# A change to a kernel

A Trainium2 kernel in raw Bass. Each change is traced through the code before it is run; then its result is given, and at the end why.

## The inputs

From the reference program:

~~~python
kernel_name = 'mk_xattn_ffn_d1_seqx_r4_268c5f'
~~~

The reference program's inputs, by name, type and shape:

~~~text
x: float32 [2, 1024, 256]
ctx_1024: float32 [2, 77, 256]
mask_BxSxS2_bk1: bool [2, 1024, 77]
L0_xattn_Wq: float32 [256, 1024]
L0_xattn_Wk: float32 [256, 1024]
L0_xattn_Wv: float32 [256, 1024]
L0_xattn_Wo: float32 [1024, 256]
L0_xattn_bo: float32 [256]
L0_ffn_w1: float32 [8, 704, 256]
L0_ffn_w2: float32 [8, 256, 704]
L0_ffn_w3: float32 [8, 704, 256]
L0_ffn_new_w1: float32 [1, 704, 256]
L0_ffn_new_w2: float32 [1, 256, 704]
L0_ffn_new_w3: float32 [1, 704, 256]
L0_ffn_gate_weight: float32 [8, 256]
L0_ffn_new_gate_weight: float32 [1, 256]
L0_ffn_gate_bias: float32 [1]
~~~

## The kernel

This version passes the check below. Parts that the changes do not touch are left out, as marked.

~~~python
from contextlib import ExitStack
import numpy as np
import concourse.bass as bass
from concourse import mybir
F32, F16, BF16 = mybir.dt.float32, mybir.dt.float16, mybir.dt.bfloat16
I32, U32, U8 = mybir.dt.int32, mybir.dt.uint32, mybir.dt.uint8
ALU = mybir.AluOpType
ACT = mybir.ActivationFunctionType
AX = mybir.AxisListType
P = 128
B, N, D = 2, 1024, 256
T = B * N
J = 77
HEADS, DH = 16, 64
# ... lines 15 to 26 left out
NT = T // P
# ... lines 28 to 34 left out
K1 = 11
NF1 = 2 * K1 - 8
# ... lines 37 to 46 left out
def at_least(eng, sem, n):
    if n > 0:
        eng.wait_ge(sem, n)
def build(nc, x, ctxT, mask, wq, wk, wv, wo, bo, wt, gate, gbias, consts, out):
    with ExitStack() as ctx:
# ... lines 52 to 71 left out
        eps = sb("eps", [P, 1], F32)
# ... lines 73 to 107 left out
        vhot1, o = lview(o, [2 * K1, P], F16)
        ueq1, o = lview(o, [2, K1, NF1], F16)
# ... lines 110 to 128 left out
        mx, o = view(work, o, [2, HEADS], F32)
# ... lines 130 to 181 left out
        x_all = w_all[:, 0:NT * D * 2].bitcast(F32).rearrange("p (i d) -> p i d", d=D)
        R = {}
        o = ROUTE
        for name, shape, dt in [
            ("oh", [2, NT, E9], F32), ("s16a", [K1 + 1, E9], BF16), ("s16b", [NT + 1, E9], BF16), ("cnt", [E9], F32),
            ("cnti", [E9], I32), ("ntl", [E9], F32), ("cmul", [E9, E9], F32), ("cin", [E9], F32), ("cex", [E9], F32),
            ("lim", [E9], F32), ("first", [E9], F32), ("g128", [E9], F32), ("slot", [NT, E9], F32), ("far", [NT, E9], F32),
            ("sel", [2, NT, E9], F32), ("sgm", [2, NT], F32), ("wsum", [NT], F32), ("wrec", [NT], F32),
            ("cwv", [2, NT], F32), ("sl", [2, NT], F32), ("sli", [2, NT], I32), ("pi", [2, NT], I32), ("ti", [2, NT], I32),
            ("pf", [2, NT], F16), ("tf", [2, NT], F16), ("val", [2, 2, NT], F16), ("pad", [NF2], F32), ("cws", [NF2], F32),
            ("ef", [NF2], F32), ("u1", [2, K1, 3, NF1], F16),
        ]:
            if name == "sel":
                assert o <= ROUTE_MID, (o, ROUTE_MID)
            if name == "slot":
                R["ecmp"], _ = view(work, o, [NF2, E9], F32)
            if name == "u1":
                R["ueq2"], o2 = view(work, o, [2, NT, NF2], F16)
            R[name], o = view(work, o, shape, dt)
            o = (o + 3) // 4 * 4
        assert max(o, o2) <= ROUTE_END, (o, o2, ROUTE_END)
        con_in, bc_in, ctx_in, wv_in, mask_in = (sem(n) for n in ("con_in", "bc_in", "ctx_in", "wv_in", "mask_in"))
        wk_in, wq_in, wo_in, xall_in = sems("wk_in", 2), sems("wq_in", 4), sems("wo_in", 2), sems("xall_in", 3)
        setup = sem("setup")
        cpy = sem("cpy")
        mask_ok = sem("mask_ok")
        stats1, stat1_ok, rstd1 = sem("stats1"), sem("stat1_ok"), sem("rstd1")
        vz_ok, kv_mm, k_ok = (sem(n) for n in ("vz_ok", "kv_mm", "k_ok"))
        v_half = sems("v_half", 2)
        a_mm, a_hi_ok, a_lo_ok = sem("a_mm"), sem("a_hi_ok"), sem("a_lo_ok")
        b_mm, b_hi_ok, b_lo_ok = sem("b_mm"), sem("b_hi_ok"), sem("b_lo_ok")
        w_in = sems("w_in", SLOTS)
        w_sc_ok, w_hi_ok, w_lo_ok = sem("w_sc_ok"), sem("w_hi_ok"), sem("w_lo_ok")
        x_in, xr_in = sems("x_in", 2), sems("xr_in", 2)
        x1_out, xn2_out, xn2_late = sems("x1_out", 2), sems("xn2_out", 2), sems("xn2_late", 2)
        xn_ok, xt_mm, xh_ok, xl_ok, sc_mm = (sem(n) for n in ("xn_ok", "xt_mm", "xh_ok", "xl_ok", "sc_mm"))
        max_ok, sub_ok, exp_ok, sum_ok, rec_ok, norm_ok = (sem(n) for n in (
            "max_ok", "sub_ok", "exp_ok", "sum_ok", "rec_ok", "norm_ok"))
        pt_mm, ph_ok, pl_ok, out_mm, xb_ok, x1_ok = (sem(n) for n in ("pt_mm", "ph_ok", "pl_ok", "out_mm", "xb_ok", "x1_ok"))
        st_ok, mv_ok, ve_ok, rstd_ok, xn2_ok = (sem(n) for n in ("st_ok", "mv_ok", "ve_ok", "rstd_ok", "xn2_ok"))
        xn2t_mm, xn2t_ok, gate_mm, lg_ok = (sem(n) for n in ("xn2t_mm", "xn2t_ok", "gate_mm", "lg_ok"))
        rt = sem("rt")
        cut_ok, max8_ok = sem("cut_ok"), sem("max8_ok")
        x0_mm, x0h_ok, x0l_ok = sem("x0_mm"), sem("x0h_ok"), sem("x0l_ok")
        s16_ok, rank_mm, top_ok, sig_ok, v1_ok, u1_ok, v2_ok, map_mm, idx_ok, eid_ok, tab_ok = (sem(n) for n in (
            "s16_ok", "rank_mm", "top_ok", "sig_ok", "v1_ok", "u1_ok", "v2_ok", "map_mm", "idx_ok", "eid_ok", "tab_ok"))
        zero_ok, zero_out = sem("zero_ok"), sem("zero_out")
        g_in, s_out = sems("g_in", 2), sems("s_out", 2)
        fxh_ok, fxl_ok, w13_mm, silu_ok, h_ok = (sem(n) for n in (
            "fxh_ok", "fxl_ok", "w13_mm", "silu_ok", "h_ok"))
        hh_ok, hl_ok, w2_mm, y_ok = (sem(n) for n in ("hh_ok", "hl_ok", "w2_mm", "y_ok"))
        xt_in, ht_in = sems("xt_in", 2), sems("ht_in", 2)
        xv = x.rearrange("(i p) d -> i p d", p=P)
        LAG_OUT, LAG_X1, LAG_XN2, LAG_G = 2, 3, 4, 5
        A_FIRST, A_LAST, W_STEP = -2, NT + LAG_G, 2
        W_PRE = 4
        WARM, WARM_IDS, WARM_OUT = 40, 30, 16
        def on(s, lag):
            return 0 <= s - lag < NT
        def cap(n):
            return min(n, NT)
        F_FIRST, F_LAST = -3, NF + 5
        Y_BANKS = (7, 4)
        def onf(s, lag):
            return 0 <= s - lag < NF
        def turned(eng, t):
            n = t // 2 + (t % 2)
            if t >= 0 and n > 0:
                eng.wait_ge(xt_in[t % 2], 16 * n)
        W_LAST = W_STEP + 2 * EARLY - W_PRE // 2
        def on_w(n):
            return W_STEP <= n < W_LAST
        def w_at(n):
            return W_PRE + 2 * (n - W_STEP)
        def w_place(c):
            if c < W_PRE:
                return 4 * EARLY - W_PRE + c
            return c - W_PRE if c < 4 * EARLY else c
        def w_chunk(c, plane):
            q = w_place(c)
            off = (q // 4) * 2 * WC + plane * WC + (q % 4) * QC
            return w_all[:, off:off + QC]
        def stored(eng, i):
            if i < 0:
                return
            if i < K1:
                eng.wait_ge(xn2_out[i % 2], 16 * (i // 2 + 1))
            else:
                eng.wait_ge(xn2_late[i % 2], 16 * ((i - K1) // 2 + 1))
        def chunk_pairs(c):
            return range(c * P // PJ, min((c * P + P - 1) // PJ, PAIRS - 1) + 1)
        def b_bank(c):
            return ps[:, B_BANKS[c], :].rearrange("p (b d) -> p b d", b=B)
        K_BANKS, A_BANKS, V_BANKS, B_BANKS = (0, 1, 6, 7), (2, 3, 4, 5, 0, 1), (3, 4, 5, 6), (3, 4, 5, 6, 3, 4, 5, 6, 0, 1)
        RANK_BANK, ID_BANK, CW_BANK, X0_BANK = (0, 5), (1, 6), 5, 4
        A_TURN = 4
        WARM_BANK, WARM_LATE = 5, 2
        B_CUTS = (0, 4, NCH)
        X_CUTS = (0, 2, 4, NT)
        def rank_of(ph):
            n = (K1 if ph == 0 else NT) + 1
            return ps[:, RANK_BANK[ph], 0:n * E9].rearrange("p (i e) -> p i e", e=E9)
        def map_of(ph):
            if ph == 0:
                return [ps[:, ID_BANK[0], 0:NF1]] + [ps[:, CW_BANK, v * NF1:(v + 1) * NF1] for v in range(2)]
            return [ps[:, ID_BANK[1], v * NF2:(v + 1) * NF2] for v in range(3)]
        block = ctx.enter_context(nc.Block())
        @block.sync
        def _(sp):
            half = INNER // 2
            sp.dma_start(ctx_sb, ctxT.rearrange("(k p) j -> p k j", p=P)).then_inc(ctx_in, 16)
            for g in range(2):
# ... lines 294 to 320 left out
            def load_w(c):
                at_least(sp, w_lo_ok, c - SLOTS + 1)
                q = w_place(c)
                sp.dma_start(stage[:, c % SLOTS, :], wt[q // 4, :, q % 4 * QC:(q % 4 + 1) * QC]).then_inc(w_in[c % SLOTS], 16)
            def load_x(i):
                at_least(sp, xn_ok, i - 1)
                sp.dma_start(xbuf[:, i % 2], xv[i]).then_inc(x_in[i % 2], 16)
            def load_xr(i):
                at_least(sp, x1_ok, i - 1)
# ... lines 330 to 333 left out
            def store_xn2(i):
                sp.wait_ge(xn2_ok, i + 1)
                landed = xn2_out[i % 2] if i < K1 else xn2_late[i % 2]
# ... lines 337 to 367 left out
            def turn_hidden(t):
                at_least(sp, w2_mm, t - 1)
                sp.wait_ge(hl_ok, t + 1)
                sp.dma_start_transpose(out=ht[:, t % 2], in_=hs[:, t % 2]).then_inc(ht_in[t % 2], 16)
            def turn_tokens(t):
                at_least(sp, w13_mm, 4 * (t - 1))
                sp.wait_ge(fxl_ok, t)
                sp.dma_start_transpose(out=xt[:, t % 2], in_=xs[:, t % 2]).then_inc(xt_in[t % 2], 16)
            def fstep(n):
# ... lines 377 to 382 left out
                if onf(n, 1):
                    turn_hidden(n - 1)
                if onf(n, -2) and n > -2:
# ... lines 386 to 396 left out
            for k in range(2):
                sp.wait_ge(s_out[k], 16 * (NF // 2))
        @block.tensor
        def _(pe):
# ... lines 401 to 405 left out
            def key_side(m0, m1):
                for m in range(m0, m1):
                    pe.wait_ge(k_ok, PAIRS if m >= 2 else m + 1)
                    pe.wait_ge(wq_in[m // 2], 16)
                    at_least(pe, a_lo_ok, 2 * m - 4)
# ... lines 411 to 418 left out
            def value_side():
                pe.wait_ge(wv_in, 16)
                for m in range(PAIRS):
                    for r in range(2):
                        at_least(pe, v_half[r], m - 3)
                    head_values(wv_sb, m, V_BANKS[m % 4])
            def make_b(c0, c1):
                for c in range(c0, c1):
                    if c < 8:
                        at_least(pe, b_lo_ok, c - 3)
                    else:
                        pe.wait_ge(sub_ok, 3 + c - 7)
# ... lines 431 to 440 left out
            def warm(n, bank):
                for _ in range(n):
                    pe.matmul(ps[:, bank, 0:P], onesb[:], onesb[:], start=True, stop=True)
            pe.wait_ge(cpy, 1)
            warm(WARM, WARM_BANK)
            pe.wait_ge(ctx_in, 16)
            for m in range(PAIRS):
                pe.wait_ge(wk_in[m // (PAIRS // 2)], 16)
                at_least(pe, k_ok, m - 3)
                head_values(wk_sb, m, K_BANKS[m % 4])
            key_side(0, A_TURN)
            def norm_turn(i):
                pe.wait_ge(xn_ok, i + 1)
                at_least(pe, lg_ok, i - 1 - LAG_G)
# ... lines 455 to 457 left out
            def scores(i):
# ... lines 459 to 461 left out
                for c, nh in enumerate(SC_H):
                    at_least(pe, sub_ok, 3 * i + (c - 2))
# ... lines 464 to 466 left out
                              maskf[:, i * J:(i + 1) * J].unsqueeze(1).to_broadcast([P, nh, J]), start=True, stop=False)
                    for k in range(KD):
                        for lhs, rhs in ((x_h, a_hi_f), (x_l, a_hi_f), (x_h, a_lo_f)):
                            col = b * HJ + k * B * HJ + h0 * J
                            mm = pe.matmul(dst, lhs[:, par, k, :], rhs[:, col:col + w], start=False,
                                           stop=(k == KD - 1 and rhs is a_lo_f))
                    mm.then_inc(sc_mm, 1)
                    h0 += nh
            def prob_turn(i):
                pe.wait_ge(norm_ok, i + 1)
                for g, c0 in enumerate((0, 4, 8)):
                    at_least(pe, ph_ok, 3 * i + g - 2)
                    at_least(pe, pl_ok, 3 * i + g - 2)
                    for c in range(c0, min(c0 + 4, NCH)):
                        mm = pe.transpose(ps[:, 3 + g, (c % 4) * P:(c % 4 + 1) * P], ebuf[i % 2][:, c * P:(c + 1) * P],
                                          con[:, C_ID:C_ID + P])
                    mm.then_inc(pt_mm, 1)
            def project(i):
                b = i // TPB
                at_least(pe, x1_ok, i)
                for c in range(NCH):
                    if c % 4 == 0:
                        pe.wait_ge(pl_ok, 3 * i + c // 4 + 1)
                    for n, (lhs, rhs) in enumerate(((pt_h, b_hi_f), (pt_l, b_hi_f), (pt_h, b_lo_f))):
                        col = b * (NCH * D) + c * D
                        mm = pe.matmul(ps[:, 6, 0:D], lhs[:, c, :], rhs[:, col:col + D],
                                       start=(c == 0 and n == 0), stop=(c == NCH - 1 and n == 2))
                mm.then_inc(out_mm, 1)
            def gate_turn(i):
                pe.wait_ge(xn2_ok, i + 1)
                at_least(pe, lg_ok, i)
                pe.wait_ge(xl_ok, cap(i + LAG_G + 2))
                pe.wait_ge(xh_ok, cap(i + LAG_G + 2))
                for k in range(KD):
                    mm = pe.transpose(ps[:, 7, k * P:(k + 1) * P], xn2b[:, i % 2, k * P:(k + 1) * P], con[:, C_ID:C_ID + P])
                mm.then_inc(xn2t_mm, 1)
            def gate_logits(i):
                pe.wait_ge(xn2t_ok, i + 1)
                for k in range(KD):
                    mm = pe.matmul(ps[:, 7, D:D + E9], xn2t[:, k, :], gate_sb[:, k, :],
                                   start=(k == 0), stop=(k == KD - 1))
                mm.then_inc(gate_mm, 1)
            def ranks(ph):
                n = K1 if ph == 0 else NT
                pe.wait_ge(s16_ok, ph + 1)
                at_least(pe, tab_ok, ph)
                s16 = R["s16a"] if ph == 0 else R["s16b"]
                rank = ps[:, RANK_BANK[ph], 0:(n + 1) * E9]
                pe.matmul(rank, trib[:], s16.rearrange("p i e -> p (i e)"), start=True, stop=False, skip_group_check=True)
                for i in range(n):
                    mm = pe.matmul(rank[:, (i + 1) * E9:].rearrange("p (i e) -> p i e", e=E9), onesb[:],
                                   s16[:, i, :].unsqueeze(1).to_broadcast([P, n - i, E9]), start=False, stop=(i == n - 1),
                                   skip_group_check=True)
                mm.then_inc(rank_mm, 1)
            def first_ids():
                for q in range(2 * K1):
                    pe.wait_ge(v1_ok, q // K1 + 1)
                    mm = pe.matmul(map_of(0)[0], vhot1[:, q, :], R["u1"][:, q // K1, q % K1, 0, :],
                                   start=(q == 0), stop=(q == 2 * K1 - 1))
                mm.then_inc(map_mm, 1)
            def first_weights():
                pe.wait_ge(u1_ok, 1)
                for q in range(2 * K1):
                    mm = pe.matmul(ps[:, CW_BANK, 0:2 * NF1], vhot1[:, q, :],
                                   R["u1"][:, q // K1, q % K1, 1:3, :].rearrange("p v t -> p (v t)"),
                                   start=(q == 0), stop=(q == 2 * K1 - 1))
                mm.then_inc(map_mm, 1)
            def second_map():
                for q in range(2 * NT):
                    pe.wait_ge(v2_ok, q // 8 + 1)
                    hot = vhot2a[:, q, :] if q < V2 else vhot2b[:, q - V2, :]
                    mm = pe.matmul(ps[:, ID_BANK[1], 0:3 * NF2], hot, u2[:, q // NT, q % NT].rearrange("p v t -> p (v t)"),
                                   start=(q == 0), stop=(q == 2 * NT - 1))
                mm.then_inc(map_mm, 1)
            def step(n):
                if n == LAG_OUT:
                    pe.wait_ge(b_lo_ok, NCH - 3)
                if n == NT - 1:
                    gate_turn(n - LAG_G)
                if on(n, LAG_OUT):
                    prob_turn(n - LAG_OUT)
                if n in (0, 1):
                    scores(n)
                    if n == 0:
                        value_side()
                    norm_turn(n + 1)
                    make_b(*B_CUTS[n:n + 2])
                elif on(n, -1):
                    norm_turn(n + 1)
                if n == LAG_OUT:
                    pe.wait_ge(b_lo_ok, NCH)
                if on(n, 0) and n not in (0, 1):
                    scores(n)
                if n == LAG_G:
                    pe.wait_ge(bc_in, 48)
                if n == NT - 1:
                    gate_logits(n - LAG_G)
                elif on(n, LAG_G):
                    gate_turn(n - LAG_G)
                if on(n, LAG_OUT):
                    project(n - LAG_OUT)
                if on(n, LAG_G) and n != NT - 1:
                    gate_logits(n - LAG_G)
            def first_turn():
                pe.wait_ge(g_in[0], 16)
                pe.wait_ge(pl_ok, 3 * NT)
                for k in range(KD):
                    mm = pe.transpose(ps[:, X0_BANK, k * P:(k + 1) * P], xg[:, 0, k * P:(k + 1) * P], con[:, C_ID:C_ID + P])
                mm.then_inc(x0_mm, 1)
            def drain():
                prob_turn(NT - 2)
                gate_turn(NT - LAG_G)
                ranks(0)
                project(NT - 2)
                gate_logits(NT - LAG_G)
                prob_turn(NT - 1)
                gate_turn(NT + 1 - LAG_G)
                pe.wait_ge(sub_ok, 3 * NT)
                warm(WARM_IDS, WARM_LATE)
                first_ids()
                gate_logits(NT + 1 - LAG_G)
                warm(WARM_OUT, WARM_LATE)
                project(NT - 1)
                first_turn()
                gate_turn(NT - 3)
                gate_logits(NT - 3)
                gate_turn(NT - 2)
                gate_logits(NT - 2)
            pe.wait_ge(con_in, 16)
            for n in range(A_FIRST, 0):
                step(n)
            key_side(A_TURN, PAIRS)
            pe.wait_ge(a_lo_ok, HEADS)
            pe.wait_ge(setup, 1)
            pe.wait_ge(mask_ok, 1)
            for n in range(NT):
                step(n)
            drain()
            def weights(off, n):
                return w_all[:, bass.ds(off, n)]
            def up(t, wbase, after_gates):
                if t == 0:
                    pe.wait_ge(x0l_ok, 1)
                else:
                    turned(pe, t)
                half = HID // 2
                for c in range(4):
                    if c < 2:
                        at_least(pe, silu_ok, 2 * t + (c - 1))
                    else:
                        at_least(pe, h_ok, 2 * t + (c - 3))
                    for k in range(KD):
                        for n, (block, pl) in enumerate(((k, 0), (KD + k, 0), (k, 1))):
                            off = pl * WC + k * 2 * HID + c * half
                            mm = pe.matmul(ps[:, c, 0:half], xt[:, t % 2, block, :], weights(wbase + off, half),
                                           start=(k == 0 and n == 0), stop=(k == KD - 1 and n == 2))
                    mm.then_inc(w13_mm, 1)
                    if c == 1:
                        after_gates()
            def down(t, wbase):
                at_least(pe, y_ok, t - 1)
                pe.wait_ge(ht_in[t % 2], (t // 2) * 16 + 16)
                for c in range(HC):
                    terms = ((c, 0), (HC + c, 0), (c, 1)) if c < HC - 1 else ((c, 0), (c, 1))
                    for n, (block, pl) in enumerate(terms):
                        mm = pe.matmul(ps[:, Y_BANKS[t % 2], 0:D], ht[:, t % 2, block, :],
                                       weights(wbase + (pl * WC + W13C + c * D), D),
                                       start=(c == 0 and n == 0), stop=(c == HC - 1 and n == 1))
                mm.then_inc(w2_mm, 1)
            def expert(t):
                pe.wait_ge(eid_ok, 1 if t < NF1 else 2)
                return pe.value_load(eid[0:1, t:t + 1], min_val=0, max_val=E9 - 1)
            eids = {0: expert(0)}
            def next_expert(t):
# ... lines 641 to 663 left out
        def _(act):
# ... lines 665 to 692 left out
            def x_high(i):
                act.wait_ge(xt_mm, i + 1)
                at_least(act, sc_mm, 3 * (i - 1))
                act.activation(x_h[:, i % 2], ps[:, 7, 0:D].rearrange("p (k t) -> p k t", k=KD), ACT.Copy).then_inc(xh_ok, 1)
            def exp(i):
                act.wait_ge(sub_ok, 3 * i + 3)
                act.activation(ebuf[i % 2][:, 0:HJ], ebuf[i % 2][:, 0:HJ], ACT.Exp, scale=DH ** -0.5).then_inc(exp_ok, 1)
            def p_high(i):
                at_least(act, out_mm, i)
# ... lines 702 to 705 left out
            def gate_copy(i):
                act.wait_ge(xn2t_mm, i + 1)
                at_least(act, gate_mm, i)
                act.activation(xn2t, ps[:, 7, 0:D].rearrange("p (k t) -> p k t", k=KD), ACT.Copy).then_inc(xn2t_ok, 1)
            def sigmoids():
                act.wait_ge(top_ok, NT)
                act.activation(R["sgm"], top_val[:, 0:2 * NT].rearrange("p (i k) -> p k i", k=2), ACT.Sigmoid).then_inc(sig_ok, 1)
            def step(n):
                if on(n, LAG_OUT):
                    p_high(n - LAG_OUT)
                if n == 0:
                    act.wait_ge(vz_ok, 1)
                    for m in range(4):
                        v_even(m)
                    exp(n)
                    for m in range(4, PAIRS):
                        v_even(m)
                if on(n, -1):
                    x_high(n + 1)
                if n == -1:
                    for h in range(2 * A_TURN, HEADS):
                        a_high(h)
                if n == W_STEP:
                    act.wait_ge(stat1_ok, 3)
                if n == W_STEP + 2:
                    act.wait_ge(b_mm, NCH)
                if n == NT - 1:
                    gate_copy(n - LAG_G)
                if on_w(n):
                    w_high(w_at(n))
                    w_high(w_at(n) + 1)
                if n == LAG_G:
                    act.wait_ge(zero_out, 32)
                if on(n, LAG_G) and n != NT - 1:
                    gate_copy(n - LAG_G)
                if n == 0:
                    for c in range(W_PRE - 1):
                        b_high(c, c + 1)
                        w_high(c)
                    b_high(W_PRE - 1, B_CUTS[1])
                if n == 1:
                    b_high(B_CUTS[1], B_CUTS[1] + 2)
                if on(n, 0) and n > 0:
                    exp(n)
                if n == 1:
                    b_high(B_CUTS[1] + 2, NCH)
                    w_high(W_PRE - 1)
            def first_high():
                act.wait_ge(x0_mm, 1)
                act.activation(xt[:, 0, 0:KD, :], ps[:, X0_BANK, 0:D].rearrange("p (k t) -> p k t", k=KD),
                               ACT.Copy).then_inc(x0h_ok, 1)
            for n in range(A_FIRST, NT):
                step(n)
            act.wait_ge(sc_mm, 3 * NT)
            p_high(NT - 2)
            gate_copy(NT - LAG_G)
            w_direct(4 * EARLY)
            p_high(NT - 1)
            gate_copy(NT + 1 - LAG_G)
            w_direct(4 * EARLY + 1)
            first_high()
            gate_copy(NT - 3)
            w_direct(4 * EARLY + 2)
            def fx_high(t):
                turned(act, t - 2)
                act.wait_ge(g_in[t % 2], (t // 2) * 16 + 16)
                act.activation(xs[:, t % 2, 0:D], xg[:, t % 2], ACT.Copy).then_inc(fxh_ok, 1)
            def silu(t):
                at_least(act, hl_ok, t - 1)
                for c in range(2):
                    act.wait_ge(w13_mm, 4 * t + c + 1)
                    act.activation(sg[:, t % 2, c * HID // 2:(c + 1) * HID // 2], ps[:, c, 0:HID // 2], ACT.Silu,
                                   scale=1.0 / SP_W).then_inc(silu_ok, 1)
            def h_high(t):
                at_least(act, ht_in[t % 2], (t // 2) * 16)
                act.wait_ge(h_ok, 2 * t + 2)
                act.activation(hs[:, t % 2, 0:HID], sg[:, t % 2], ACT.Copy).then_inc(hh_ok, 1)
            def weigh(t):
                act.wait_ge(w2_mm, t + 1)
                at_least(act, s_out[t % 2], (t // 2) * 16)
                act.activation(yb[:, t % 2], ps[:, Y_BANKS[t % 2], 0:D], ACT.Copy, scale=cw_all[:, t:t + 1]).then_inc(y_ok, 1)
            def fstep(n):
                if onf(n, 1):
                    h_high(n - 1)
                if onf(n, -2) and n > -2:
                    fx_high(n + 2)
                if n == -1:
                    gate_copy(NT - 2)
                    w_direct(4 * EARLY + 3)
                    act.wait_ge(out_mm, NT)
                if n == 4:
                    w_direct(4 * E9 - 1)
                if n == 1:
                    sigmoids()
                if onf(n, 0):
                    silu(n)
                if n == 0:
                    gate_copy(NT - 1)
                if n == 3:
                    act.wait_ge(tab_ok, 1)
                    for k in range(2):
                        act.wait_ge(x1_out[k], 16 * NT // 2)
                    stored(act, NT - 2)
                    stored(act, NT - 1)
                if n == NF1 + 3:
                    act.wait_ge(tab_ok, 2)
                if onf(n, 3):
                    weigh(n - 3)
                if n == 2:
                    act.wait_ge(map_mm, 2)
                    w_direct(4 * E9 - 4)
                    w_direct(4 * E9 - 3)
                if n == 3:
                    w_direct(4 * E9 - 2)
            for n in range(F_FIRST, F_LAST):
                fstep(n)
        @block.vector
        def _(dve):
            dve.memset(onesb[:], 1.0)
            dve.memset(xn2t, 0.0).then_inc(zero_ok, 1)
            dve.memset(ebuf[0][:, HJ:HJP], 0.0)
            dve.memset(ebuf[1][:, HJ:HJP], 0.0)
            dve.memset(mhalf[:], -0.5)
            dve.memset(eps[:], LN_EPS).then_inc(cpy, 1)
            def v_odd(m):
                rows, j0 = slice(DH, P), m * PJ + J
                dve.wait_ge(kv_mm, PAIRS + m + 1)
                dve.tensor_copy(vz[rows, m % 2, :, j0:j0 + J],
                                ps[rows, V_BANKS[m % 4], 0:B * J].rearrange("p (b j) -> p b j", b=B)).then_inc(v_half[1], 1)
            def b_low(c0, c1):
                for c in range(c0, c1):
                    dve.wait_ge(b_hi_ok, c + 1)
                    dve.scalar_tensor_tensor(out=b_lo[:, :, c, :], in0=b_bank(c), scalar=SP_B, in1=b_hi[:, :, c, :],
                                             op0=ALU.mult, op1=ALU.subtract).then_inc(b_lo_ok, 1)
            def stats1_of(i):
                dve.bn_stats(st_all[:, i * 6:(i + 1) * 6], x_all[:, i, :]).then_inc(stats1, 1)
            def aggregate1(i0, i1):
                for i in range(i0, i1):
                    dve.wait_ge(stats1, i + 1)
                    ins = dve.bn_aggr(mv_all[:, i, :], st_all[:, i * 6:(i + 1) * 6])
                ins.then_inc(stat1_ok, 1)
            def a_low(h0, h1):
                for h in range(h0, h1):
                    dve.wait_ge(a_hi_ok, h + 1)
                    src = ps[:, A_BANKS[h % 6], 0:KD * B * J].rearrange("p (k b j) -> p k b j", k=KD, b=B)
                    dve.tensor_tensor(a_lo[:, :, :, h * J:(h + 1) * J], src, a_hi[:, :, :, h * J:(h + 1) * J],
                                      ALU.subtract).then_inc(a_lo_ok, 1)
            dve.wait_ge(xall_in[0], 16)
            for i in range(X_CUTS[1]):
                stats1_of(i)
            aggregate1(0, X_CUTS[1])
            a_low(0, 2)
            def normalise(i):
                at_least(dve, x_in[i % 2], (i // 2) * 16)
                at_least(dve, xt_mm, i - 1)
# ... lines 861 to 872 left out
            def maxima(i):
                for c, (h0, nh, src) in enumerate(score_banks()):
                    dve.wait_ge(sc_mm, 3 * i + (c + 1))
                    dve.tensor_reduce(mx[:, i % 2, h0:h0 + nh], src, AX.X, ALU.max).then_inc(max_ok, 1)
            def shift(i):
                at_least(dve, pt_mm, 3 * (i - 1))
                for c, (h0, nh, src) in enumerate(score_banks()):
                    dve.wait_ge(max_ok, 3 * i + (c + 1))
                    dve.tensor_tensor(ebuf[i % 2][:, h0 * J:(h0 + nh) * J].rearrange("p (h j) -> p h j", j=J), src,
                                      mx[:, i % 2, h0:h0 + nh].unsqueeze(2).to_broadcast([P, nh, J]),
                                      ALU.subtract).then_inc(sub_ok, 1)
            def sums(i):
# ... lines 885 to 888 left out
                at_least(dve, norm_ok, i - 1)
                dve.reciprocal(rr[:, i % 2], rs[:, i % 2]).then_inc(rec_ok, 1)
            def p_low(i):
                for g, (c0, c1) in enumerate(((0, 4), (4, 8), (8, 10))):
                    dve.wait_ge(ph_ok, 3 * i + g + 1)
                    dve.scalar_tensor_tensor(out=pt_l[:, c0:c1, :],
                                             in0=ps[:, 3 + g, 0:(c1 - c0) * P].rearrange("p (c t) -> p c t", t=P),
                                             scalar=SP_P, in1=pt_h[:, c0:c1, :], op0=ALU.mult,
                                             op1=ALU.subtract).then_inc(pl_ok, 1)
            def residual(i):
                dve.wait_ge(out_mm, i + 1)
                dve.wait_ge(xb_ok, i + 1)
                at_least(dve, x1_out[i % 2], (i // 2) * 16)
                at_least(dve, xn2_ok, i - 1)
# ... lines 903 to 907 left out
            def aggregate(i):
                dve.wait_ge(st_ok, i + 1)
                at_least(dve, xn2_ok, i - 1)
                at_least(dve, rstd_ok, i - 1)
                dve.bn_aggr(mv2[:, i % 2], st6[:, i % 2]).then_inc(mv_ok, 1)
            def normalise2(i):
                dve.wait_ge(rstd_ok, i + 1)
                stored(dve, i - 2)
                at_least(dve, xn2t_mm, i - 1)
# ... lines 917 to 921 left out
            def pick(i):
# ... lines 923 to 926 left out
                at_least(dve, top_ok, i)
# ... lines 928 to 944 left out
            def experts_of(ph):
                lo, hi = (0, K1) if ph == 0 else (K1, NT)
# ... lines 947 to 982 left out
            def first_slots():
                rank, n = rank_of(0), K1
# ... lines 985 to 993 left out
            def first_rows():
                link(tile_hot(ueq1, K1, NF1))
                link(tile_value(r["u1"][:, :, :, 0, :], ueq1, 0, K1, NF1))
                for k in range(2):
                    row_hot(vhot1[:, k * K1:(k + 1) * K1, :], r["pf"][:, k, 0:K1], K1).then_inc(v1_ok, 1)
# ... lines 999 to 1043 left out
                row_hot(hot, pf, 8).then_inc(v2_ok, 1)
            def step(n):
                if on(n, 1):
                    sums(n - 1)
                if n == 1:
                    b_low(B_CUTS[1], B_CUTS[1] + 2)
                if on(n, LAG_OUT):
                    p_low(n - LAG_OUT)
                if on(n, -1) and n not in (0, 1):
                    x_low(n + 1)
                if on(n, LAG_X1):
                    residual(n - LAG_X1)
                if on(n, 0):
                    maxima(n)
                if on(n, LAG_X1):
                    stats(n - LAG_X1)
                if on(n, 0):
                    shift(n)
                if on(n, LAG_X1):
                    aggregate(n - LAG_X1)
                if n == 0:
                    dve.wait_ge(vz_ok, 1)
                    for m in range(PAIRS):
                        v_odd(m)
                if n in (0, 1):
                    x_low(n + 1)
                if n == 0:
                    dve.wait_ge(rstd1, 4)
                if n == 2:
                    dve.wait_ge(rstd1, 6)
                if on(n, -2):
                    normalise(n + 2)
                if on(n, LAG_XN2):
                    normalise2(n - LAG_XN2)
                if n == 0:
                    dve.wait_ge(xall_in[2], 16)
                    for c in range(B_CUTS[1]):
                        b_low(c, c + 1)
                        for i in range(X_CUTS[2] + 3 * c, X_CUTS[2] + 3 * c + 3):
                            stats1_of(i)
                    aggregate1(X_CUTS[2], NT)
                if n == 1:
                    b_low(B_CUTS[1] + 2, NCH)
                    dve.wait_ge(bc_in, 48)
                if on(n, LAG_G):
                    logits(n - LAG_G)
                    pick(n - LAG_G)
            def first_low():
                dve.wait_ge(x0h_ok, 1)
                dve.tensor_tensor(xt[:, 0, KD:2 * KD, :], ps[:, X0_BANK, 0:D].rearrange("p (k t) -> p k t", k=KD),
                                  xt[:, 0, 0:KD, :], ALU.subtract).then_inc(x0l_ok, 1)
            def drain():
                dve.wait_ge(xt_mm, NT)
                dve.memset(r["s16a"][:, K1, :], 0.0)
                dve.memset(r["s16b"][:, NT, :], 0.0)
                experts_of(0)
                sums(NT - 1)
                residual(NT - 3)
                p_low(NT - 2)
                stats(NT - 3)
                aggregate(NT - 3)
                first_slots()
                normalise2(NT - 4)
                logits(NT - LAG_G)
                residual(NT - 2)
                first_rows()
                stats(NT - 2)
                aggregate(NT - 2)
                rows_of(0)
                p_low(NT - 1)
                pick(NT - LAG_G)
                normalise2(NT - 3)
                logits(NT + 1 - LAG_G)
                pick(NT + 1 - LAG_G)
                w_rest(4 * EARLY)
                residual(NT - 1)
                first_low()
                stats(NT - 1)
                aggregate(NT - 1)
                normalise2(NT - 2)
                logits(NT - 3)
                pick(NT - 3)
                w_rest(4 * EARLY + 1)
            dve.wait_ge(rstd1, 2)
            step(A_FIRST)
            a_low(2, 2 * A_TURN)
            step(A_FIRST + 1)
            a_low(2 * A_TURN, HEADS)
            dve.wait_ge(xall_in[1], 16)
            for i in range(X_CUTS[1], X_CUTS[2]):
                stats1_of(i)
            aggregate1(X_CUTS[1], X_CUTS[2])
            for n in range(NT):
                step(n)
            drain()
            def first_shares():
                shares()
                link(tile_value(r["u1"][:, :, :, 1, :], ueq1, 1, K1, NF1))
                tile_value(r["u1"][:, :, :, 2, :], ueq1, 2, K1, NF1).then_inc(u1_ok, 1)
            def fx_low(t):
                dve.wait_ge(fxh_ok, t)
                dve.tensor_tensor(xs[:, t % 2, D:2 * D], xg[:, t % 2], xs[:, t % 2, 0:D], ALU.subtract).then_inc(fxl_ok, 1)
            def hidden(t):
                for c in range(2):
                    cols = slice(c * HID // 2, (c + 1) * HID // 2)
                    dve.wait_ge(silu_ok, 2 * t + c + 1)
                    dve.wait_ge(w13_mm, 4 * t + c + 3)
                    dve.scalar_tensor_tensor(out=sg[:, t % 2, cols], in0=ps[:, 2 + c, 0:HID // 2], scalar=1.0 / SP_W,
                                             in1=sg[:, t % 2, cols], op0=ALU.mult, op1=ALU.mult).then_inc(h_ok, 1)
            def h_low(t):
                dve.wait_ge(hh_ok, t + 1)
                dve.tensor_tensor(hs[:, t % 2, HID:HC * P], sg[:, t % 2, HCUT:HID], hs[:, t % 2, HCUT:HID], ALU.subtract)
                dve.tensor_tensor(hs[:, t % 2, HC * P:HB * P], sg[:, t % 2, 0:HCUT], hs[:, t % 2, 0:HCUT],
                                  ALU.subtract).then_inc(hl_ok, 1)
            def fstep(n):
                if onf(n, 1):
# ... lines 1160 to 1162 left out
                if onf(n, -2) and n > -2:
# ... lines 1164 to 1172 left out
                if onf(n, 0):
# ... lines 1174 to 1209 left out
        def _(pool):
# ... lines 1211 to 1224 left out
            pool.tensor_scalar(maskb, mask8, MASKED, None, ALU.mult).then_inc(mask_ok, 1)
            rstd_first(X_CUTS[1], X_CUTS[2], 1)
            def w_low(c):
                pool.wait_ge(w_hi_ok, c + 1)
                pool.tensor_tensor(w_chunk(c, 1), stage[:, c % SLOTS, :], w_chunk(c, 0), ALU.subtract).then_inc(w_lo_ok, 1)
            def norm(i):
                pool.wait_ge(rec_ok, i + 1)
                e3 = ebuf[i % 2][:, 0:HJ].rearrange("p (h j) -> p h j", j=J)
                pool.tensor_tensor(e3, e3, rr[:, i % 2].unsqueeze(2).to_broadcast([P, HEADS, J]), ALU.mult).then_inc(norm_ok, 1)
            def bias(i):
                pool.wait_ge(xr_in[i % 2], (i // 2) * 16 + 16)
                pool.tensor_tensor(xrb[:, i % 2], xrb[:, i % 2], bo_b[:], ALU.add).then_inc(xb_ok, 1)
            def rstd(i):
                pool.wait_ge(mv_ok, i + 1)
                pool.tensor_tensor(ve2[:, i % 2], mv2[:, i % 2, 1:2], eps[:], ALU.add).then_inc(ve_ok, 1)
                pool.wait_ge(ve_ok, i + 1)
                pool.tensor_tensor(rstd2[:, i % 2], ve2[:, i % 2], mhalf[:, 0:1], ALU.pow).then_inc(rstd_ok, 1)
            def step(n):
                if n == 2:
                    pool.wait_ge(bc_in, 48)
                if on(n, 2):
                    bias(n - 2)
                if on_w(n - 1):
                    w_low(w_at(n - 1) + 1)
                if n == 0:
                    w_low(0)
                    w_low(1)
                if on(n, 1):
                    norm(n - 1)
                if n == 1:
                    w_low(2)
                    rstd_first(X_CUTS[2], NT, 2)
                    w_low(W_PRE - 1)
                if on_w(n):
                    w_low(w_at(n))
                if on(n, LAG_X1):
                    rstd(n - LAG_X1)
            for n in range(A_FIRST, NT + 1):
                step(n)
            bias(NT - 1)
            pool.wait_ge(idx_ok, 1)
            pool.wait_ge(zero_out, 32)
            pool.wait_ge(pt_mm, 3 * NT)
            stored(pool, K1 - 2)
            stored(pool, K1 - 1)
            def gather(t):
                at_least(pool, g_in[t % 2], (t // 2) * 16)
                if t == 2:
                    pool.wait_ge(x0_mm, 1)
                at_least(pool, fxl_ok, t - 2)
                pool.indirect_dma_start(out=xg[:, t % 2], out_offset=None, in_=xn2_rows[0:K1 * P, :] if t < NF1 else xn2_rows,
                                        in_offset=bass.IndirectOffsetOnAxis(ap=idx_all[:, t:t + 1], axis=0)
                                        ).then_inc(g_in[t % 2], 16)
            def scatter(t):
                at_least(pool, s_out[t % 2], (t // 2) * 16)
                pool.wait_ge(y_ok, t + 1)
                at_least(pool, s_out[1 - t % 2], ((t + 1) // 2) * 16)
                pool.indirect_dma_start(out=acc, out_offset=bass.IndirectOffsetOnAxis(ap=idx_all[:, t:t + 1], axis=0),
                                        in_=yb[:, t % 2], in_offset=None, compute_op=ALU.add).then_inc(s_out[t % 2], 16)
            def fstep(n):
                if n == 4:
                    for k in range(2):
                        pool.wait_ge(x1_out[k], 16 * NT // 2)
                if onf(n, 4):
                    scatter(n - 4)
                if n + 3 == NF1:
                    pool.wait_ge(idx_ok, 2)
                    stored(pool, NT - 2)
                    stored(pool, NT - 1)
                if n == -1:
                    rstd(NT - 2)
                    rstd(NT - 1)
                if onf(n, -3):
                    gather(n + 3)
            for n in range(F_FIRST, F_LAST):
                fstep(n)
def shape_constants():
    c = np.zeros((P, C_ALL), np.float32)
    p = np.arange(P)
    c[:, C_ID:C_ID + P] = np.eye(P)
    c[:, C_TRI:C_TRI + P] = p[:, None] < p[None, :]
    c[:, C_IOTA:C_IOTA + P] = p[None, :]
    c[:, C_REV:C_REV + E9] = E9 - np.arange(E9)
    c[:, C_LT:C_LT + E9 * E9] = (np.arange(E9)[None, :] <= np.arange(E9)[:, None]).reshape(-1)
    c[:, C_TOK:C_TOK + NT] = np.arange(NT)[None, :] * P + p[:, None] - T
    c[:, C_P] = p
    return c
def kernel(**inputs):
    import concourse.bacc as bacc
    from concourse.bass_utils import run_bass_kernel_spmd
    a = {k: np.asarray(v) for k, v in inputs.items()}
    w1 = np.concatenate([a["L0_ffn_w1"], a["L0_ffn_new_w1"]])
    w2 = np.concatenate([a["L0_ffn_w2"], a["L0_ffn_new_w2"]])
    w3 = np.concatenate([a["L0_ffn_w3"], a["L0_ffn_new_w3"]])
    w13 = np.concatenate([w1, w3], axis=1).reshape(E9, 2 * HID, KD, P).transpose(0, 3, 2, 1).reshape(E9, P, W13C)
    w2t = np.concatenate([w2.transpose(0, 2, 1), w2.transpose(0, 2, 1)[:, HCUT:HID]], axis=1)
    w2t = w2t.reshape(E9, HC, P, D).transpose(0, 2, 1, 3).reshape(E9, P, HC * D)
    arrays = {
        "x": a["x"].reshape(T, D),
        "ctxT": a["ctx_1024"].reshape(B * J, D).T,
        "mask": np.ascontiguousarray(a["mask_BxSxS2_bk1"].reshape(NT, P, J).transpose(1, 0, 2)).reshape(P, NT * J).view(np.uint32),
        "wq": a["L0_xattn_Wq"].T,
        "wk": a["L0_xattn_Wk"],
        "wv": a["L0_xattn_Wv"],
        "wo": a["L0_xattn_Wo"],
        "bo": a["L0_xattn_bo"],
        "wt": np.concatenate([w13, w2t], axis=2),
        "gate": np.concatenate([a["L0_ffn_gate_weight"], a["L0_ffn_new_gate_weight"]]).T,
        "gbias": np.concatenate([np.zeros(E9 - 1, np.float32), a["L0_ffn_gate_bias"]]),
        "consts": shape_constants(),
    }
    nc = bacc.Bacc("TRN2", target_bir_lowering=False, num_devices=1)
    ins, args = {}, []
    for name, v in arrays.items():
        v = np.ascontiguousarray(v)
        ins["in_" + name] = v
        args.append(nc.dram_tensor("in_" + name, v.shape, mybir.dt.from_np(v.dtype), kind="ExternalInput").ap())
    out = nc.dram_tensor("out_rows", (TR, D), F32, kind="ExternalOutput").ap()
    build(nc, *args, out)
    r = run_bass_kernel_spmd(nc, [ins], core_ids=[0])
    return r.results[0]["out_rows"][:T].reshape(B, N, D)
~~~

## The check

Each version is built for the chip and then run in the instruction-level simulator with its race detector on. The run must end, and the outputs must be finite and agree with the reference within bounds. A version can fail by a data race, a semaphore race, a deadlock, NaN or inf, wrong values, a read of memory that it has not written, or a refusal by the build. The simulator fills memory that was never written with NaN and refuses most reads of bytes that still belong to an earlier tile.

## Change 1, to the kernel above

~~~diff
--- before.py
+++ after.py
@@ -1278,7 +1278,7 @@
             def scatter(t):
                 at_least(pool, s_out[t % 2], (t // 2) * 16)
                 pool.wait_ge(y_ok, t + 1)
-                at_least(pool, s_out[1 - t % 2], ((t + 1) // 2) * 16)
+                pass
                 pool.indirect_dma_start(out=acc, out_offset=bass.IndirectOffsetOnAxis(ap=idx_all[:, t:t + 1], axis=0),
                                         in_=yb[:, t % 2], in_offset=None, compute_op=ALU.add).then_inc(s_out[t % 2], 16)
             def fstep(n):
~~~

### Trace

1. The diff has one hunk, in `scatter(t)` on the Pool queue. It replaces `at_least(pool, s_out[1 - t % 2], ((t + 1) // 2) * 16)` by `pass`. It touches the semaphores `s_out[0]` and `s_out[1]`, and the order among the accumulating indirect DMAs into the DRAM tensor `acc`. No buffer, shape or index changes.

2. What the removed wait counted. `s_out[t % 2]` gets 16 from each scatter of that parity.
 - t = 0: the wait is on `s_out[1]` for (1 // 2) * 16 = 0, so no wait.
 - t = 1: `s_out[0]` for (2 // 2) * 16 = 16, which is scatter 0 landed.
 - t = 2: `s_out[1]` for (3 // 2) * 16 = 16, scatter 1 landed.
 - t = 3: `s_out[0]` for 32, scatters 0 and 2 landed.
 - t = 13: `s_out[0]` for 7 * 16 = 112, scatters 0 to 12 of even parity landed.
 So the removed line made each scatter wait for the one directly before it.

3. What remains. `at_least(pool, s_out[t % 2], (t // 2) * 16)` gives t = 1: 0; t = 2: `s_out[0]` at 16, scatter 0; t = 3: `s_out[1]` at 16, scatter 1. That orders scatter t behind scatter t - 2 only. `pool.wait_ge(y_ok, t + 1)` orders it behind the ACT instruction `weigh(t)`.

4. Can `y_ok` carry the order of scatter t - 1 into scatter t? `weigh(t)` waits for `w2_mm` at t + 1 and `at_least(act, s_out[t % 2], (t // 2) * 16)`. For t = 1 that is `s_out[1]` at 0; for t = 2, `s_out[0]` at 16. It again names scatter t - 2. `down(t)` waits for `y_ok` at t - 1 and `ht_in`, which never name `s_out`. Nothing in this chain names scatter t - 1.

5. Can the Pool queue itself carry it? In `fstep(n)`, between scatter(n - 4) and scatter(n - 3) stand gather(n + 3) and its waits: `g_in[t % 2]` at (t // 2) * 16, `fxl_ok` at t - 2; at n + 3 == NF1 also the waits on `idx_ok` and in `stored`. These concern gathers, the DVE and, at n + 3 == NF1, the stores of `xn2_rows`. For scatter 0 (n = 4) and scatter 1 (n = 5), gather(7) lies between; it waits for `g_in[1]` at 48, gathers 1, 3 and 5, and `fxl_ok` at 5. No scatter completion is among them. The waits on `x1_out` at n = 4 come before scatter 0. On the SP side, `sp.wait_ge(s_out[k], 16 * (NF // 2))` comes after the whole loop. Lines 377 to 396 of SP and 1160 to 1209 of DVE are partly left out, but the waits that lead to `y_ok` on ACT and PE are mostly printed; hidden waits there on the other parity's `s_out` are not to be assumed.

6. Does one queue order two DMAs? The Trainium skill's page "DMA: Bandwidth & Descriptors" states that two DMAs through the same engine or queue are not ordered in their writes, and that only the completion semaphore orders them. For an accumulate it says that the destination is read and written later, with nothing holding the bytes, so another accumulate landing between is lost.

7. Do the two touch the same bytes? Both use `out=acc` whole, with rows chosen by `idx_all[:, t:t + 1]`. The code gives each token two picks (`"sel"`, `"pf"` have shape [2, ...]), and those picks belong to different experts, thus to different tiles. A token whose two experts sit in neighbouring tiles t - 1 and t makes the two scatters add to one row. Unfilled slots are also pointed somewhere: `C_TOK` holds token - T, and the output has `TR` rows of which `[:T]` are returned, so padding rows past T look to be shared by tiles as well. Even if a detector used the whole access pattern of `acc` instead of the indices, the ranges would overlap.

8. Is the overlap in time real? Scatter 0 issues when `y_ok` is 1, scatter 1 when `y_ok` is 2. The skill gives about 2 µs of fixed DMA cost, and an expert step of PE work for one tile may be longer than that. Then the times might not overlap, and the simulated values could come out right. A race detector that works by ordering still finds two writes to `acc` with no semaphore path between them. The passing code spent a line solely on this order, whereas the buffer `yb` needs only the same-parity wait.

9. Other faults. Removing a wait adds no cycle. Each wait on `s_out[t % 2]` still sees increments of one parity, each held behind the previous one, so the remaining counts stay unambiguous. No memory goes unwritten.

10. Weighed: the pair scatter(t - 1), scatter(t) on `acc` is unordered on every schedule, first at t = 1. Wrong values through a lost addition are possible but depend on timing. The forecast is a data race on DRAM; the residue of doubt is whether the detector treats accumulating DMAs on one queue as ordered.

Verdict before the run: it fails with a data race (chance of passing: 14 in 100).

### Result

The version failed with a data race.

~~~text
RaceCondition: Single-core race (core 0)
READ(out_rows) without proper synchronization with prior op WRITE(out_rows) that updates s_out1 to 16, but this READ only waited on s_out1 >= 0. Both are SDMA packets (numbered per (queue, engine) ring, over the whole run, in the order their producers registered them): prior is packet #9 on SWDGE queue 0 (qPoolDynamic) engine 0; current is packet #11 on SWDGE queue 0 (qPoolDynamic) engine 11: different SDMA engines of one queue, and nothing but a waited semaphore orders packets across engines. Remedy: wait the earlier DMA's semaphore before issuing the later one, or keep every packet of one de [cut]
Prior Instruction I-14277 :  PL DMACopy out=[dt.float32@out_rows_set:[[256, 2176], [1, 256]]] in=[dt.float32@work_set+6016:[[9332, 128], [1, 256]], dt.uint32@idx_all_set+1:[[40, 128], [1, 1]], R[Pool_last_index_14275]] queue=qPoolDynamic mode=Copy oob_is_err=True cce_op=AluOpType.add single_packet=False ant_dge_precooked=False  update:S[s_out1]+=16
Current Instruction I-14287 :  PL DMACopy out=[dt.float32@out_rows_set:[[256, 2176], [1, 256]]] in=[dt.float32@work_set+5760:[[9332, 128], [1, 256]], dt.uint32@idx_all_set+2:[[40, 128], [1, 1]], R[Pool_last_index_14285]] queue=qPoolDynamic mode=Copy oob_is_err=True cce_op=AluOpType.add single_packet=False ant_dge_precooked=False  update:S[s_out0]+=16
~~~

## Why change 1 failed

Another version passed the same check. Against the failing version (the hunks that bear on the fault; 8 others are left out):

~~~diff
--- before.py
+++ after.py
@@ -1278,7 +1285,7 @@
             def scatter(t):
                 at_least(pool, s_out[t % 2], (t // 2) * 16)
                 pool.wait_ge(y_ok, t + 1)
-                pass
+                at_least(pool, s_out[1 - t % 2], ((t + 1) // 2) * 16)
                 pool.indirect_dma_start(out=acc, out_offset=bass.IndirectOffsetOnAxis(ap=idx_all[:, t:t + 1], axis=0),
                                         in_=yb[:, t % 2], in_offset=None, compute_op=ALU.add).then_inc(s_out[t % 2], 16)
             def fstep(n):
~~~

The two instructions are `scatter(1)` and `scatter(2)`. I-14277 reads `idx_all_set+1` and raises `s_out1`; I-14287 reads `idx_all_set+2` and raises `s_out0`. Both carry `cce_op=AluOpType.add`, so each reads and writes rows of `out_rows`.

With `pass` in place, `scatter(2)` waits only for `s_out[0]` at (2 // 2) * 16 = 16, which is scatter 0, and for `y_ok` at 3. The `weigh(2)` behind that count also waits only for `s_out[0]` at 16. Nothing printed on the way to `scatter(2)` waits for `s_out[1]`, which matches "only waited on s_out1 >= 0". The packets sit on engines 0 and 11 of one queue, and by the message only a waited semaphore orders them.

The deciding rule stands in both the message and the Trainium skill's DMA page: one queue does not order a DMA's read behind an earlier DMA's write on another of its engines.

The repair's `at_least(pool, s_out[1 - t % 2], ((t + 1) // 2) * 16)` gives 16 on `s_out[1]` at t = 2. It makes scatter 1 land before scatter 2 is issued, so it cures the fault. The passing kernel was protected by this same line.

A chip could be harmed too: the skill page says that an accumulate landing between another's read and write is lost. No chip run is shown.

The trace in hindsight. The forecast was right. Steps 3 to 6 decided it: the same-parity wait reaches only scatter t - 2, `y_ok` adds nothing, and the queue gives no write order.

Step 10 put the first unordered pair at t = 1, while the message reports scatters 1 and 2, so t = 2. In the printed code scatter 1 also lacks a wait on scatter 0, so the step is not shown to be false; why that pair was not reported is not shown.

Step 5 set aside left-out SP and DVE lines; the message confirms for the reported pair that no wait on `s_out1` was found. Step 8's timing was a guess. The result settles step 10's doubt whether accumulates on one queue count as ordered: across different engines of the queue, they do not. Step 7's shared padding rows remain likely; the message shows 2176 rows against T = 2048, 128 extra.

To carry over. When a wait between accumulating indirect DMAs on alternating semaphores is removed, check whether any remaining wait still names the directly preceding DMA's semaphore; the same-parity wait covers only the one two back, and the shared queue does not order the later DMA's reads behind the earlier one's writes.
